# A change to a kernel

A Trainium2 kernel in raw Bass. Each change is traced through the code before it is run; then its result is given, and at the end why.

## The inputs

From the reference program:

~~~python
kernel_name = 'mk_lm_tower_d1_tok_ids512_r4_6e5a39'
~~~

The reference program's inputs, by name, type and shape:

~~~text
x: int32 [2, 1024]
mask_BS_i1_0: int32 [2, 1024]
itok_BS_0_999: int32 [2, 1024]
itok_BS_0_63: int32 [2, 1024]
mask_BS_i0_1: int32 [2, 1024]
mask_BS_b0_1: bool [2, 1024]
L0_tok_emb: float32 [128, 192]
L0_tok_Wq: float32 [2, 192, 192]
L0_tok_bq: float32 [2, 192]
L0_tok_Wk: float32 [2, 192, 192]
L0_tok_bk: float32 [2, 192]
L0_tok_Wv: float32 [2, 192, 192]
L0_tok_bv: float32 [2, 192]
L0_tok_Wo: float32 [2, 192, 192]
L0_tok_bo: float32 [2, 192]
L0_tok_W1: float32 [2, 768, 192]
L0_tok_b1: float32 [2, 768]
L0_tok_W2: float32 [2, 192, 768]
L0_tok_b2: float32 [2, 192]
L0_tok_g1: float32 [2, 192]
L0_tok_beta1: float32 [2, 192]
L0_tok_g2: float32 [2, 192]
L0_tok_beta2: float32 [2, 192]
L0_tok_gf: float32 [192]
L0_tok_betaf: float32 [192]
L0_tok_Wc: float32 [128, 192]
L0_tok_bc: float32 [128]
L0_attn_decay_logit: float32 [128]
L0_attn_W_out: float32 [128, 128]
L0_attn_b_out: float32 [128]
L0_attn_conv_w: float32 [128, 1, 5]
L0_attn_conv_b: float32 [128]
L0_attn_ln1_g: float32 [128]
L0_attn_ln1_b: float32 [128]
L0_attn_ln2_g: float32 [128]
L0_attn_ln2_b: float32 [128]
L0_attn_W1: float32 [256, 128]
L0_attn_b1: float32 [256]
L0_attn_W2: float32 [128, 256]
L0_attn_b2: float32 [128]
L0_ffn_Wg: float32 [128, 8]
L0_ffn_bg: float32 [8]
L0_ffn_W1: float32 [8, 128, 512]
L0_ffn_b1: float32 [8, 512]
L0_ffn_W2: float32 [8, 512, 128]
L0_ffn_b2: float32 [8, 128]
~~~

## The kernel

This version passes the check below. Parts that the changes do not touch are left out, as marked.

~~~python
from contextlib import ExitStack
import numpy as np
import concourse.bass as bass
from concourse import mybir
ALU = mybir.AluOpType
ACT = mybir.ActivationFunctionType
AX = mybir.AxisListType
F32 = mybir.dt.float32
BF16 = mybir.dt.bfloat16
F16 = mybir.dt.float16
I32 = mybir.dt.int32
U8 = mybir.dt.uint8
P = 128
B, T = 2, 1024
NB = T // P
CH = 512
NC = T // CH
BPC = CH // P
L, D, H, FF = 2, 192, 12, 768
DH = D // H
DLO, DHI = P, D - P
DM = 128
HID = 256
KC = 5
E, EH = 8, 512
EPS = 1e-5
# ... lines 27 to 40 left out
NT = (B * T + E * (P - 1)) // P
REGION = B * T + P
# ... lines 43 to 56 stand in the diff
ROW = U - LEAD
# ... lines 58 to 64 stand in the diff
        work_sems = []
        def sem(name, work=True):
            s = ctx.enter_context(nc.semaphore(name))
            if work:
                work_sems.append(s)
            return s
        ps = [ctx.enter_context(nc.psum_tensor(f"bank{i}", [P, CH], F32)) for i in range(8)]
# ... lines 72 to 92 left out
        idf = sb("idf", [P, P], F32)
# ... lines 94 to 96 left out
        colc = sb("colc", [P, 4], F32)
        bm = sb("bm", [P, D], F32)
        ones = sb("ones", [P, P], F32)
        onesb = sb("onesb", [P, P], BF16)
        epst = sb("epst", [P, 1], F32)
# ... lines 102 to 106 left out
        q0s = sb("q0s", [P, H, H], BF16)
# ... lines 108 to 128 left out
        cmv = sb("cmv", [P, 2, NB, 2], F32)
        cve = sb("cve", [P, 2, NB], F32)
        crs = sb("crs", [P, 2, NB], F32)
# ... lines 132 to 135 left out
        wos = sb("wos", [P, DM], F32)
        bo2s = sb("bo2s", [2, DM], F32)
        l12 = sb("l12", [P, 4], F32)
        aw1s = sb("aw1s", [P, HID], F32)
        ab1s = sb("ab1s", [P, 2], F32)
# ... lines 141 to 161 stand in the diff
                return layers.enter_context(nc.sbuf_tensor(name, shape, dt))
            stack = lsb("stack", [P, 2 * H, T], BF16)
# ... lines 164 to 167 left out
            hid = lsb("hid", [P, FF // P, CH], F32)
        h0 = sb("h0", [P, T], F32)
# ... lines 170 to 175 stand in the diff
            x1 = rsb("x1", T)
            st = rsb("st", T)
            d1 = rsb("d1", T)
# ... lines 179 to 198 stand in the diff
        pfull = hid[0:H, 0:4, :].rearrange("p (i a) b -> p i (a b)", i=2)
        padw = (ata[0:1, :], atb[0:1, :])
        arrive = sem("arrive", False)
        go = sem("go", False)
# ... lines 203 to 214 stand in the diff
        e_relu = sem("e_relu", False)
        ey_mm = sem("ey_mm", False)
        o_ready = sem("o_ready", False)
        dest_ready = sem("dest_ready", False)
        o_out = [sem(f"o_out{i}", False) for i in range(OBUF)]
# ... lines 220 to 280 left out
        z_ready = sem("z_ready")
        z_mm = sem("z_mm")
        ln_out = sem("ln_out")
# ... lines 284 to 289 left out
        c_rstd = sem("c_rstd")
# ... lines 291 to 293 left out
        lg_mm = sem("lg_mm")
        lg_sub = sem("lg_sub")
# ... lines 296 to 301 stand in the diff
        assert last - first + 1 == len(work_sems)
        ROUNDS = 1 + L + 1
        class Link:
            def __init__(self, eng, own):
                self.eng, self.own, self.count = eng, own, 0
            def link(self, ins):
                self.count += 1
                ins.then_inc(self.own, 1)
                self.eng.wait_ge(self.own, self.count)
# ... lines 311 to 316 left out
        class Stages:
            def __init__(self, eng):
                self.eng, self.count = eng, 0
            def meet(self):
                self.arrive()
                self.pass_()
# ... lines 323 to 325 left out
            def pass_(self):
                self.eng.wait_ge(stage, 4 * self.count)
# ... lines 328 to 338 left out
        def blk(n, k=1):
            return slice(n * P, (n + k) * P)
        def nat_bank(v):
            return ps[v % 4] if v < LEAD else ps[v % 2]
        def half(b):
            return slice(b * HH, (b + 1) * HH)
        consts = [
            (idf[:, :], ident), (bandf[:, :, :], band), (colc[:, :], cols), (embs[:, :], emb),
            (lfa[:, :], lnf[0:DLO, :]), (lfb[0:DHI, :], lnf[DLO:D, :]),
# ... lines 348 to 354 stand in the diff
        @block.sync
        def _(sp):
            def load_qkv(l):
                w = wqkv[bass.ds(l, 1), :, :].rearrange("o k n -> (o k) n")
# ... lines 359 to 377 left out
            with sp.Fori(0, B) as b:
                sp.dma_start(idsi, x[bass.ds(b, 1), :].to_broadcast([P, T])).then_inc(ids_in, 16)
                sp.dma_start(padu[:, :], pad[bass.ds(b, 1), :]).then_inc(pad_in, 16)
# ... lines 381 to 384 left out
                with sp.Fori(0, L) as l:
                    sp.dma_start(stack[R_BIAS:R_MAX, 0:H, :].rearrange("p h t -> p (h t)"), qrows).then_inc(rows_in, 16)
                    sp.dma_start(stack[R_MAX:K_ALL, H:2 * H, :].rearrange("p h t -> p (h t)"), krows).then_inc(rows_in, 16)
# ... lines 388 to 397 left out
                    load_qkv(1 - l)
# ... lines 399 to 435 stand in the diff
                                            pattern=[[1, D]], channel_multiplier=-DH))
            ch.link(nc.gpsimd.affine_select(out=bm[:, :], in_=bm[:, :], compare_op=ALU.is_ge, fill=0.0, base=DH - 1,
# ... lines 438 to 447 left out
            def rstd_of_half(j, w, c):
# ... lines 449 to 451 left out
                nc.gpsimd.tensor_tensor(crs[:, w, cb], cve[:, w, cb], colc[:, 3:4].to_broadcast([P, BPC]),
                                        ALU.pow).then_inc(c_rstd, 1)
            with pool.Fori(0, B) as b:
                end_round(pool, b * ROUNDS, True)
                with pool.Fori(0, L) as l:
# ... lines 457 to 459 left out
                    for s in range(U + 18):
                        u = s - 1
                        if 0 <= u < U and u % SHARE != SHARE - 1:
# ... lines 463 to 466 left out
                            nc.gpsimd.tensor_tensor(p2[:, u % RING, 0:w], p32[:, u % RING, 0:w], p1[:, u % RING, 0:w],
                                                    ALU.subtract).then_inc(p2_pool, 1)
                        n, r = divmod(s, H)
                        for g, at in ((0, 4), (1, 10)):
                            if r == at and n < NB:
# ... lines 472 to 478 left out
                                nc.gpsimd.tensor_tensor(
                                    pvt[:, g, 0, :, :], v0b[:, half(g), :],
                                    eg[:, n % 4, half(g)].unsqueeze(2).to_broadcast([P, HH, DH]),
                                    ALU.mult).then_inc(pvg_ready, 1)
# ... lines 483 to 492 left out
                for j in range(2 * NC):
                    rstd_of_half(j, *divmod(j, NC))
                sg.meet()
                for j in range(NB, 2 * NB):
                    rstd_of(j)
# ... lines 498 to 509 stand in the diff
            for i in range(NT):
                pool.wait_ge(dest_ready, i + 1)
                pool.wait_ge(o_ready, i + 1)
                nc.gpsimd.indirect_dma_start(
                    out=flat, out_offset=bass.IndirectOffsetOnAxis(ap=dest[:, i:i + 1], axis=0),
                    in_=ot[:, i % OBUF, :], in_offset=None, bounds_check=B * T - 1, oob_is_err=False).then_inc(o_out[i % OBUF], 16)
            for i in range(OBUF):
                pool.wait_ge(o_out[i], 16 * ((NT - 1 - i) // OBUF + 1))
        @block.scalar
        def _(act):
# ... lines 520 to 527 left out
            def norm_out(j, k, dst, gb):
                act.wait_ge(z_mm, j + 1)
# ... lines 530 to 532 left out
                ins.then_inc(ln_out, 1)
            def norm_out_d(n):
                act.wait_ge(z_mm, NB + n + 1)
                nc.scalar.activation(xn[:, 2 + n * P:2 + (n + 1) * P], ps[4 + n % 2][:, 0:P], ACT.Identity,
                                     bias=l12[:, 1:2], scale=l12[:, 0:1]).then_inc(ln_out, 1)
            with act.Fori(0, B) as b:
# ... lines 539 to 543 left out
                with act.Fori(0, L) as l:
                    sg.restart()
                    for n in range(NB):
                        act.wait_ge(qk_mm, n + 1)
                        nc.scalar.activation(nat[:, n, :, 0:DH],
                                             ps[n % 2][:, 0:2 * D].rearrange("p (h d) -> p h d", d=DH),
                                             ACT.Copy).then_inc(qk_p1, 1)
                        act.wait_ge(v_mm, n + 1)
                        nc.scalar.activation(vst[:, n, :, 0:DH],
                                             ps[2 + n % 2][:, 0:D].rearrange("p (h d) -> p h d", d=DH),
                                             ACT.Copy).then_inc(v_p1, 1)
# ... lines 555 to 557 left out
                        nc.scalar.activation(nat[:, n, H:2 * H, K_ROWS[1][0]:K_ROWS[1][0] + DH], r[:, H:2 * H, :],
                                             ACT.Copy).then_inc(qk_p2, 1)
                        act.wait_ge(v_res, n + 1)
                        nc.scalar.activation(vst[:, n, :, DH:2 * DH],
                                             resv[:, n % 2, :].rearrange("p (h d) -> p h d", d=DH),
                                             ACT.Copy).then_inc(v_p2, 1)
# ... lines 564 to 568 left out
                    for s in range(-LEAD, U + 18):
# ... lines 570 to 592 left out
                        if 0 <= s < U:
# ... lines 594 to 597 left out
                            nc.scalar.activation(p32[:, s % RING, 0:w], ps[2 + s % 3][:, 0:w], ACT.Exp).then_inc(p32_ready, 1)
                            nc.scalar.activation(p1[:, s % RING, 0:w], ps[2 + s % 3][:, 0:w], ACT.Exp).then_inc(p1_ready, 1)
                        for n in range(NB):
                            if s == H * (n + 1) + 9 + 1:
# ... lines 602 to 604 left out
                                nc.scalar.activation(atb[0:DHI, n * P + t0:(n + 1) * P],
                                                     ps[5][0:DHI, 2 * P + t0:3 * P], ACT.Copy).then_inc(at_copied, 1)
                    sg.meet()
                    act.wait_ge(wrest_in, 128)
                    for kind, i in SEQ_C:
# ... lines 610 to 614 left out
                        if kind == "hid":
                            act.wait_ge(h_mm, i + 1)
                            c, m = divmod(i, FF // P)
                            if c:
                                act.wait_ge(y_mm, NB + BPC)
                            nc.scalar.activation(hid[:, m, :], ps[6 + i % 2][:, :], ACT.Relu).then_inc(h_relu, 1)
# ... lines 621 to 626 left out
                nc.scalar.activation(dcol[:, 1:2], dcol[:, 0:1], ACT.Exp, scale=-1.0).then_inc(act_own, 1)
                sg.meet()
                for c in range(NC):
                    act.wait_ge(h_sums, c + 1)
                    nc.scalar.activation(h0[:, c * CH:(c + 1) * CH], ps[c][:, :], ACT.Copy).then_inc(h0_kept, 1)
# ... lines 632 to 634 left out
                for n in range(NB):
                    act.wait_ge(z_mm, 2 * NB + n + 1)
                    nc.scalar.activation(ht[:, blk(n)], ps[4 + n % 2][:, 0:P], ACT.Identity, bias=l12[:, 3:4],
                                         scale=l12[:, 2:3]).then_inc(ln_out, 1)
                sg.meet()
                for i in range(NC * 2):
                    c, m = divmod(i, 2)
                    act.wait_ge(g_mm, i + 1)
                    nc.scalar.activation(gl[:, m * T + c * CH:m * T + (c + 1) * CH], ps[6 + i % 2][:, :], ACT.Gelu,
                                         bias=ab1s[:, m:m + 1]).then_inc(g_ready, 1)
# ... lines 645 to 663 stand in the diff
            sg = Stages(dve)
# ... lines 665 to 670 stand in the diff
                if wait:
# ... lines 672 to 680 left out
            with dve.Fori(0, B) as b:
                ch.restart()
                dve.wait_ge(ids_in, 16)
                nc.vector.tensor_scalar(oneh, idsi, colc[:, 0:1], None, ALU.is_equal).then_inc(onehot_ready, 1)
# ... lines 685 to 692 left out
                with dve.Fori(0, L) as l:
# ... lines 694 to 696 left out
                    nc.vector.tensor_scalar(wqb[0:DHI + 1, 0:D], wqb[0:DHI + 1, 0:D], 0.25, None,
                                            ALU.mult).then_inc(glob_ready, 1)
                    for n in range(NB):
# ... lines 700 to 702 left out
                        nc.vector.tensor_tensor(r, heads(ps[n % 2][:, 0:2 * D]), nat[:, n, :, 0:DH],
                                                ALU.subtract).then_inc(qk_res, 1)
                        dve.wait_ge(v_p1, n + 1)
                        nc.vector.tensor_tensor(rv, heads(ps[2 + n % 2][:, 0:D]), vst[:, n, :, 0:DH],
                                                ALU.subtract).then_inc(v_res, 1)
# ... lines 708 to 865 left out
                for c in range(NC):
                    dve.wait_ge(c_rstd, c + 1)
# ... lines 868 to 871 left out
                for n in range(NB):
                    dve.wait_ge(c_rstd, NC + n // BPC + 1)
                    if n >= 2:
                        dve.wait_ge(z_mm, NB + n - 1)
                    c_normed(1, n, x1, zt[:, n % 2, 0:DM]).then_inc(z_ready, 1)
                sg.meet()
                ch.link(nc.vector.tensor_scalar(d1, xn[:, 2:2 + T], dcol[:, 2:3], None, ALU.mult))
                nc.vector.tensor_tensor_scan(st, dcol[:, 3:4].to_broadcast([P, T]), d1, 0.0, ALU.mult,
                                             ALU.add).then_inc(s_ready, 1)
                for k in range(NB + 1):
# ... lines 882 to 885 left out
                    if k >= 1:
                        n = k - 1
                        if n >= 2:
                            dve.wait_ge(z_mm, 2 * NB + n - 1)
                        normed(NB + n, x1[:, blk(n)], zt[:, n % 2, 0:DM]).then_inc(z_ready, 1)
                sg.meet()
                for c in range(NC):
# ... lines 893 to 895 left out
                    ch.link(nc.vector.tensor_tensor(trow[:, c * BPC:(c + 1) * BPC, DM:2 * DM],
                                                    h0[:, cs].rearrange("p (n m) -> p n m", m=DM),
                                                    x1[:, cs].rearrange("p (n m) -> p n m", m=DM), ALU.add))
                    for n in range(c * BPC, (c + 1) * BPC):
                        ins = nc.vector.bn_stats(cst[:, n, :], trow[:, n, DM:2 * DM])
                    ch.link(ins)
# ... lines 902 to 994 stand in the diff
                                                   xt[:, k % XBUF, DM:2 * DM], ALU.mult, ALU.add).then_inc(o_ready, 1)
        @block.tensor
        def _(pe):
# ... lines 998 to 1002 left out
            def ln_transpose(j, zc, width):
                pe.wait_ge(z_ready, zc + 1)
                if zc >= 2:
                    pe.wait_ge(ln_out, zc - 1)
# ... lines 1007 to 1010 left out
                ins.then_inc(z_mm, 1)
            with pe.Fori(0, B) as b:
# ... lines 1013 to 1190 left out
                for n in range(NB + 2):
                    if n < NB:
                        if n >= 4:
                            pe.wait_ge(z_ready, n - 3)
                        mm(ps[n % 4][:, 0:P], xa[:, blk(n)], idf[:, :], start=True, stop=True)
                        mm(ps[n % 4][:, P:D], xb[0:DHI, blk(n)], idf[0:DHI, 0:DHI], start=True, stop=True).then_inc(y_mm, 1)
# ... lines 1197 to 1214 left out
                for n in range(NB + 2):
                    if n < NB:
                        y = ps[n % 4][:, 0:DM]
                        if n >= 4:
                            pe.wait_ge(z_ready, 2 * NB + n - 3)
                            convolve(n)
                        mm(y, st[:, blk(n)], wos[:, :], start=False, stop=False)
                        mm(y, ones[0:2, :], bo2s[:, :], start=False, stop=True).then_inc(y_mm, 1)
# ... lines 1223 to 1231 left out
                for n in range(NB):
                    c = n // BPC
                    if n % BPC == 0:
                        pe.wait_ge(g_ready, 2 * (c + 1))
                    y = ps[c][:, blk(n % BPC)]
                    for m in range(2):
                        mm(y, gl[:, m * T + n * P:m * T + (n + 1) * P], aw2s[:, m, :], start=m == 0, stop=False)
# ... lines 1239 to 1264 stand in the diff
                if 1 <= i <= NT:
                    k = i - 1
# ... lines 1267 to 1274 stand in the diff
                    e = pe.value_load(toi[0:1, 0, k:k + 1], min_val=0, max_val=E - 1)
                    pe.wait_ge(e_relu, k + 1)
# ... lines 1277 to 1281 left out
                    ins.then_inc(ey_mm, 1)
# ... lines 1283 to 1308 left out
def kernel(**inputs):
# ... lines 1310 to 1320 left out
        return _np.concatenate([w, r], axis=1)
    def row(v):
        return v.reshape(1, -1)
    def columns(*vs):
        return _np.stack(vs, axis=-1)
# ... lines 1326 to 1328 left out
    cols = _np.zeros((P, 4), _np.float32)
    cols[:, 0] = _np.arange(P)
    cols[0:NPIECE, 1] = 1.0
    cols[R_FULL:R_MAX, 2] = 1.0
# ... lines 1333 to 1345 stand in the diff
        "w2": _np.transpose(g[t + "W2"], (0, 2, 1)),
        "rw": _np.stack([_np.concatenate([eye, g[t + "b2"][l][None, :]]) for l in range(L)]),
# ... lines 1348 to 1350 left out
        "ident": _np.eye(P, dtype=_np.float32), "band": _np.stack([low, high], axis=1), "cols": cols,
        "decay": g[a + "decay_logit"].reshape(-1, 1), "convw": g[a + "conv_w"].reshape(DM, KC),
        "wout": g[a + "W_out"].T, "bo2": _np.stack([g[a + "b_out"], g[a + "conv_b"]]),
        "ln12": columns(*(g[a + n] for n in ("ln1_g", "ln1_b", "ln2_g", "ln2_b"))),
# ... lines 1355 to 1362 stand in the diff
    nc = _bacc.Bacc("TRN2", target_bir_lowering=False, num_devices=1)
    held, args = {}, []
    for name, v in arrays.items():
        v = _np.ascontiguousarray(v)
# ... lines 1367 to 1373 left out
~~~

## The check

Each version is built for the chip and then run in the instruction-level simulator with its race detector on. The run must end, and the outputs must be finite and agree with the reference within bounds. A version can fail by a data race, a semaphore race, a deadlock, NaN or inf, wrong values, a read of memory that it has not written, or a refusal by the build. The simulator fills memory that was never written with NaN and refuses most reads of bytes that still belong to an earlier tile. The race detector takes semaphore waits and drains, with what follows from them, as order. Queue order serves between TensorE's matmuls and transposes, except in the row-tile case below; on another engine it does not order a compute instruction's write after an earlier compute instruction's read, whatever the distance. It also counts as data races, when nothing orders them, two engines on one PSUM bank and 32-partition quadrant, reads included; two matmuls from different row tiles of one tiling mode into one bank and quadrant; and two Pool instructions in which different Q7 cores both read or both write the same 16 partitions, the cores being counted from each operand's start partition. A wait on an engine's compute instruction covers its earlier compute instructions. Most reads of SBUF or PSUM bytes last written under another tensor's name are refused, padding included.

## Change 1, to the kernel above

~~~diff
--- before.py
+++ after.py
@@ -43,14 +43,15 @@
 ROWS = E * REGION
 RW = 2 * DM + 2
 NO_TOKEN = float(1 << 30)
-XBUF, OBUF = 4, 4
-RT_BEFORE, RT_BASE = 0, P
-RT_AGAIN = RT_BASE + E
-RT_STARTS = RT_AGAIN + E * NB
+XBUF, WBUF, OBUF = 4, 3, 4
+WB = EH + EH // P + DM
+RT_BASE = 0
+RT_STARTS = RT_BASE + E
 RT_TILE = RT_STARTS + B * NB
 RT_E = RT_TILE + NT
 RT_TOKEN = RT_E + E
-RT_WIDTH = RT_TOKEN + NB
+RT_PREFER = RT_TOKEN + NB
+RT_WIDTH = RT_PREFER + E
 SHARE = 6
 RING = 6
 U = NB * H
@@ -58,7 +59,7 @@
 def window(n):
     return [m for m in (n - 1, n, n + 1) if 0 <= m < NB]
 def program(nc, x, pad, emb, wqkv, wo, w1, w2, rw, lnl, lnf, wc, ident, band, cols, decay, convw, wout, bo2,
-            ln12, aw1, ab1, aw2, ab2, wg, bg, mw1, mb1, mw2, mb2, route, qrows, krows, out):
+            ln12, aw1, ab1, aw2, ab2, wg, bg, mwb, mw2, mb2, route, earlier, qrows, krows, out):
     with ExitStack() as ctx:
         def sb(name, shape, dt):
             return ctx.enter_context(nc.sbuf_tensor(name, shape, dt))
@@ -141,21 +142,23 @@
         aw2s = sb("aw2s", [P, 2, DM], F32)
         ab2s = sb("ab2s", [1, DM], F32)
         wgs = sb("wgs", [P, E], F32)
-        bgs = sb("bgs", [1, E], F32)
+        bgs = sb("bgs", [P, E], F32)
         rts = sb("rts", [P, RT_WIDTH], F32)
-        before = rts[:, RT_BEFORE:RT_BEFORE + P]
         base_of = rts[:, RT_BASE:RT_BASE + E]
-        again = rts[:, RT_AGAIN:RT_AGAIN + E * NB]
         starts = rts[:, RT_STARTS:RT_STARTS + B * NB]
         tile_no = rts[:, RT_TILE:RT_TILE + NT]
         e_no = rts[:, RT_E:RT_E + E]
         token = rts[:, RT_TOKEN:RT_TOKEN + NB]
-        gt = sb("gt", [P, 6, NB, E], F32)
-        gs = sb("gs", [P, 4, NB], F32)
-        seen = sb("seen", [P, E], F32)
-        rk = sb("rk", [P, 4, E * NB], F32)
+        prefer = rts[:, RT_PREFER:RT_PREFER + E]
+        before = sb("before", [P, P], BF16)
+        gt = sb("gt", [P, 5, NB, E], F32)
+        gs = sb("gs", [P, 3, NB], F32)
+        selb = sb("selb", [P, NB + 1, E], BF16)
+        rnk = sb("rnk", [P, 2, NB, E], F32)
+        seenb = sb("seenb", [P, E], F32)
         slotf = sb("slotf", [P, NB], F32)
         slot = sb("slot", [P, NB], I32)
+        zrow = sb("zrow", [P, RW], F32)
         xn = sb("xn", [P, T + KC - 1], F32)
         with ExitStack() as layers:
             def lsb(name, shape, dt):
@@ -170,6 +173,12 @@
         xm = sb("xm", [P, T], F32)
         trow = sb("trow", [P, NB, RW], F32)
         mw2s = sb("mw2s", [P, E, EH // P, DM], F32)
+        mwbs = sb("mwbs", [P, E, WB], F32)
+        tiles = sb("tiles", [P, 5, E], F32)
+        tmp = sb("tmp", [P, NT * E], F32)
+        tof = sb("tof", [P, 5, NT], F32)
+        toi = sb("toi", [P, 3, NT], I32)
+        tail = sb("tail", [P, E], I32)
         with ExitStack() as retention:
             def rsb(name, width):
                 return retention.enter_context(nc.sbuf_tensor(name, [P, width], F32))[:, :]
@@ -179,20 +188,12 @@
             gl = rsb("gl", 2 * T)
             ht = rsb("ht", T)
         xt = sb("xt", [P, XBUF, RW], F32)
-        w1t = sb("w1t", [P, XBUF, EH], F32)
-        b1t = sb("b1t", [P, XBUF, EH // P], F32)
-        b2t = sb("b2t", [P, XBUF, DM], F32)
+        wt = sb("wt", [P, WBUF, WB], F32)
         xtt = sb("xtt", [P, 2, P], F32)
         eht = sb("eht", [P, 2, EH // P, P], F32)
         yt = sb("yt", [P, 2, DM], F32)
         ot = sb("ot", [P, OBUF, DM], F32)
-        tiles = sb("tiles", [P, 4, E], F32)
-        tmp = sb("tmp", [P, NT * E], F32)
-        tof = sb("tof", [P, 5, NT], F32)
-        toi = sb("toi", [P, 3, NT], I32)
         dest = sb("dest", [P, NT], I32)
-        tail = sb("tail", [P, E], I32)
-        zrow = sb("zrow", [P, RW], F32)
         xs = nc.dram_tensor("xs", [ROWS, RW], F32, kind="Internal").ap()
         idsi = hid[:, 0:2, :].rearrange("p a b -> p (a b)").bitcast(I32)
         oneh = hid[:, 2:4, :].rearrange("p a b -> p (a b)")
@@ -203,12 +204,9 @@
         spare = sem("spare", False)
         const_in = sem("const_in", False)
         setup = sem("setup", False)
-        scattered = sem("scattered", False)
-        table_ready = sem("table_ready", False)
-        tail_ready = sem("tail_ready", False)
-        tail_out = sem("tail_out", False)
         moe_own = sem("moe_own", False)
         xt_in = [sem(f"xt_in{i}", False) for i in range(XBUF)]
+        w_copied = sem("w_copied", False)
         xt_mm = sem("xt_mm", False)
         xt_copied = sem("xt_copied", False)
         e_mm = sem("e_mm", False)
@@ -296,6 +294,9 @@
         lg_exp = sem("lg_exp")
         sel_ready = sem("sel_ready")
         rank_mm = sem("rank_mm")
+        scattered = sem("scattered")
+        tail_ready = sem("tail_ready")
+        tail_out = sem("tail_out")
         slot_ready = sem("slot_ready")
         mw_in = sem("mw_in")
         first, last = min(s.num for s in work_sems), max(s.num for s in work_sems)
@@ -348,7 +349,7 @@
             (wca[:, :], wc[0:DLO, :]), (wcb[0:DHI + 1, :], wc[DLO:D + 1, :]),
             (dcol[:, 0:1], decay), (cw[:, :], convw), (wos[:, :], wout), (bo2s[:, :], bo2),
             (l12[:, :], ln12), (aw1s[:, :], aw1), (ab1s[:, :], ab1), (aw2s[:, :, :], aw2), (ab2s[:, :], ab2),
-            (wgs[:, :], wg), (bgs[:, :], bg), (rts[:, :], route),
+            (wgs[:, :], wg), (bgs[:, :], bg.to_broadcast([P, E])), (rts[:, :], route), (before[:, :], earlier),
         ]
         early = 10
         block = ctx.enter_context(nc.Block())
@@ -399,37 +400,31 @@
                     sp.wait_ge(wqkv_in, 32)
                     sp.wait_ge(wrest_in, 128)
                     end_round(sp, b * ROUNDS + 1 + l)
+                sp.dma_start(mwbs[:, :, 0:EH + EH // P], mwb).then_inc(mw_in, 16)
                 sp.dma_start(mw2s[:, :, :, :], mw2).then_inc(mw_in, 16)
-                sp.wait_ge(mw_in, 16)
+                sp.dma_start(mwbs[:, :, EH + EH // P:WB], mb2.unsqueeze(0).to_broadcast([P, E, DM])).then_inc(mw_in, 16)
+                sp.wait_ge(mw_in, 48)
+                sp.wait_ge(tail_ready, 1)
+                for e in range(E):
+                    row = sp.value_load(tail[0:1, e:e + 1], min_val=0, max_val=ROWS - P)
+                    sp.dma_start(xs[bass.ds(row, P), :], zrow[:, :]).then_inc(tail_out, 16)
+                sp.wait_ge(tail_out, 16 * E)
+                sp.wait_ge(scattered, 16 * NB)
                 end_round(sp, b * ROUNDS + 1 + L)
-            sp.wait_ge(tail_ready, 1)
-            for e in range(E):
-                row = sp.value_load(tail[0:1, e:e + 1], min_val=0, max_val=ROWS - P)
-                sp.dma_start(xs[bass.ds(row, P), :], zrow[:, :]).then_inc(tail_out, 16)
-            sp.wait_ge(tail_out, 16 * E)
-            sp.wait_ge(scattered, 16 * B * NB)
-            sp.wait_ge(table_ready, 1)
             for i in range(NT):
-                e = sp.value_load(toi[0:1, 0, i:i + 1], min_val=0, max_val=E - 1)
                 row = sp.value_load(toi[0:1, 1, i:i + 1], min_val=0, max_val=ROWS - P)
                 if i >= XBUF:
                     sp.wait_ge(xt_mm, i - XBUF + 1)
-                    sp.wait_ge(e_relu, i - XBUF + 1)
                     sp.wait_ge(o_ready, i - XBUF + 1)
                     sp.wait_ge(dest_ready, i - XBUF + 1)
                 sp.dma_start(xt[:, i % XBUF, :], xs[bass.ds(row, P), :]).then_inc(xt_in[i % XBUF], 16)
-                sp.dma_start(w1t[:, i % XBUF, :],
-                             mw1[bass.ds(e, 1), :, :].rearrange("o k n -> (o k) n")).then_inc(xt_in[i % XBUF], 16)
-                sp.dma_start(b1t[:, i % XBUF, :],
-                             mb1[bass.ds(e, 1), :, :].rearrange("o k n -> (o k) n")).then_inc(xt_in[i % XBUF], 16)
-                sp.dma_start(b2t[:, i % XBUF, :],
-                             mb2[bass.ds(e, 1), :].to_broadcast([P, DM])).then_inc(xt_in[i % XBUF], 16)
         @block.gpsimd
         def _(pool):
             ch = Link(pool, pool_own)
             sg = Stages(pool)
             for t, value in ((xb[DHI:DHI + 1, :], 1.0), (atb[DHI:DHI + 1, :], 1.0), (ones[:, :], 1.0), (onesb[:, :], 1.0),
-                             (q0s[:, :, :], 0.0), (epst[:, :], EPS), (xn[:, :], 0.0), (bm[:, :], 1.0), (seen[:, :], 0.0),
+                             (q0s[:, :, :], 0.0), (epst[:, :], EPS), (xn[:, :], 0.0), (bm[:, :], 1.0), (zrow[:, :], 0.0),
+                             (selb[:, :, :], 0.0),
                              (vst[:, :, :, 3 * DH:VW], 1.0)):
                 ch.link(nc.gpsimd.memset(t, value))
             ch.link(nc.gpsimd.affine_select(out=bm[:, :], in_=bm[:, :], compare_op=ALU.is_ge, fill=0.0, base=0,
@@ -498,12 +493,12 @@
                 sg.meet()
                 for c in range(NC):
                     rstd_of_half(2 * NC + c, 0, c)
-                sg.meet()
-                pool.wait_ge(slot_ready, 1)
-                for n in range(NB):
-                    nc.gpsimd.indirect_dma_start(
-                        out=xs[:, :], out_offset=bass.IndirectOffsetOnAxis(ap=slot[:, n:n + 1], axis=0),
-                        in_=trow[:, n, :], in_offset=None).then_inc(scattered, 16)
+                for c in range(NC):
+                    pool.wait_ge(slot_ready, c + 1)
+                    for n in range(c * BPC, (c + 1) * BPC):
+                        nc.gpsimd.indirect_dma_start(
+                            out=xs[:, :], out_offset=bass.IndirectOffsetOnAxis(ap=slot[:, n:n + 1], axis=0),
+                            in_=trow[:, n, :], in_offset=None).then_inc(scattered, 16)
                 sg.meet()
                 end_round(pool, b * ROUNDS + 1 + L, True)
             flat = out.rearrange("b t m -> (b t) m")
@@ -645,19 +640,27 @@
                 for n in range(NB):
                     act.wait_ge(z_mm, 3 * NB + n + 1)
                     nc.scalar.activation(xm[:, blk(n)], ps[4 + n % 2][:, 0:P], ACT.Copy).then_inc(ln_out, 1)
-                sg.meet()
-                act.wait_ge(lg_sub, 1)
-                nc.scalar.activation(gt[:, 2, :, :], gt[:, 1, :, :], ACT.Exp).then_inc(lg_exp, 1)
+                for c in range(NC):
+                    act.wait_ge(lg_sub, c + 1)
+                    hb = slice(c * BPC, (c + 1) * BPC)
+                    nc.scalar.activation(gt[:, 2, hb, :], gt[:, 1, hb, :], ACT.Exp).then_inc(lg_exp, 1)
                 sg.meet()
                 end_round(act, b * ROUNDS + 1 + L)
-            for i in range(NT):
-                act.wait_ge(e_mm, i + 1)
-                if i >= 2:
-                    act.wait_ge(ey_mm, i - 1)
-                for m in range(EH // P):
-                    ins = nc.scalar.activation(eht[:, i % 2, m, :], ps[2 + i % 2][:, blk(m)], ACT.Relu,
-                                               bias=b1t[:, i % XBUF, m:m + 1])
-                ins.then_inc(e_relu, 1)
+            for i in range(NT + 1):
+                if i < NT:
+                    act.wait_ge(xt_mm, i + 1)
+                    if i >= 2:
+                        act.wait_ge(e_mm, i - 1)
+                    nc.scalar.activation(xtt[:, i % 2, :], ps[i % 2][:, 0:P], ACT.Copy).then_inc(xt_copied, 1)
+                if i >= 1:
+                    k = i - 1
+                    act.wait_ge(e_mm, k + 1)
+                    if k >= 2:
+                        act.wait_ge(ey_mm, k - 1)
+                    for m in range(EH // P):
+                        ins = nc.scalar.activation(eht[:, k % 2, m, :], ps[2 + k % 2][:, blk(m)], ACT.Relu,
+                                                   bias=wt[:, k % WBUF, EH + m:EH + m + 1])
+                    ins.then_inc(e_relu, 1)
         @block.vector
         def _(dve):
             ch = Link(dve, dve_own)
@@ -665,6 +668,7 @@
             dve.wait_ge(const_in, 16 * len(consts))
             for k in range(KC):
                 nc.vector.tensor_scalar(diag[:, k, :], idf[:, :], cw[:, k:k + 1], None, ALU.mult)
+            nc.vector.tensor_copy(seenb[:, :], base_of)
             dve.drain().then_inc(setup, 1)
             dve.wait_ge(setup, 5)
             def stats(j, src, wait=True):
@@ -902,93 +906,92 @@
                     for n in range(c * BPC, (c + 1) * BPC):
                         ins = nc.vector.bn_aggr(cmv[:, 0, n, :], cst[:, n, :])
                     ins.then_inc(c_stats, 1)
-                for n in range(NB):
-                    dve.wait_ge(c_rstd, 2 * NC + n // BPC + 1)
-                    nc.vector.tensor_scalar(trow[:, n, 0:DM], trow[:, n, DM:2 * DM], cmv[:, 0, n, 0:1], crs[:, 0, n:n + 1],
-                                            ALU.subtract, ALU.mult).then_inc(z_ready, 1)
-                sg.meet()
-                dve.wait_ge(lg_mm, 1)
-                ch.link(nc.vector.tensor_copy(gt[:, 0, :, :], ps[0][:, 0:NB * E].rearrange("p (n e) -> p n e", e=E)))
-                ch.link(nc.vector.tensor_reduce(gs[:, 0, :], gt[:, 0, :, :], AX.X, ALU.max))
-                top = gs[:, 0, :].unsqueeze(2).to_broadcast([P, NB, E])
-                nc.vector.tensor_tensor(gt[:, 1, :, :], gt[:, 0, :, :], top, ALU.subtract).then_inc(lg_sub, 1)
-                ch.link(nc.vector.tensor_tensor(gt[:, 3, :, :], gt[:, 0, :, :], top, ALU.is_equal))
-                for e in range(E):
-                    ins = nc.vector.tensor_scalar(gt[:, 4, :, e], gt[:, 3, :, e], float(E - e), None, ALU.mult)
-                ch.link(ins)
-                ch.link(nc.vector.tensor_reduce(gs[:, 1, :], gt[:, 4, :, :], AX.X, ALU.max))
-                nc.vector.tensor_tensor(gt[:, 5, :, :], gt[:, 4, :, :],
-                                        gs[:, 1, :].unsqueeze(2).to_broadcast([P, NB, E]), ALU.is_equal).then_inc(sel_ready, 1)
-                by_e = "p (e n) -> p e n"
+                    dve.wait_ge(c_rstd, 2 * NC + c + 1)
+                    for n in range(c * BPC, (c + 1) * BPC):
+                        nc.vector.tensor_scalar(trow[:, n, 0:DM], trow[:, n, DM:2 * DM], cmv[:, 0, n, 0:1],
+                                                crs[:, 0, n:n + 1], ALU.subtract, ALU.mult).then_inc(z_ready, 1)
                 nc.vector.tensor_copy(trow[:, :, 2 * DM + 1].bitcast(I32), token)
-                dve.wait_ge(lg_exp, 1)
-                ch.link(nc.vector.tensor_reduce(gs[:, 2, :], gt[:, 2, :, :], AX.X, ALU.add))
-                nc.vector.reciprocal(trow[:, :, 2 * DM], gs[:, 2, :])
-                dve.wait_ge(rank_mm, 1)
-                inside = ps[1][:, 0:NB * E].rearrange("p (n e) -> p e n", e=E)
-                counts = ps[1][:, NB * E:2 * NB * E].rearrange("p (n e) -> p e n", e=E)
-                cnt, cum, at = (rk[:, i, :].rearrange(by_e, n=NB) for i in range(3))
-                ch.link(nc.vector.tensor_copy(cnt, counts))
-                ch.link(nc.vector.tensor_tensor(rk[:, 3, 0:E], cnt[:, :, 0], seen[:, :], ALU.add))
-                ch.link(nc.vector.tensor_tensor(at, inside, cnt, ALU.subtract))
-                ch.link(nc.vector.tensor_copy(cnt[:, :, 0], rk[:, 3, 0:E]))
-                ch.link(nc.vector.tensor_tensor_scan(rk[:, 1, :], again, rk[:, 0, :], 0.0, ALU.mult, ALU.add))
-                ch.link(nc.vector.tensor_tensor(at, at, cum, ALU.add))
-                ch.link(nc.vector.tensor_tensor(at, at, base_of.unsqueeze(2).to_broadcast([P, E, NB]), ALU.add))
-                ch.link(nc.vector.tensor_tensor(at, at, gt[:, 5, :, :].rearrange("p n e -> p e n"), ALU.mult))
-                ch.link(nc.vector.tensor_reduce(slotf[:, :], rk[:, 2, :].rearrange("p (e n) -> p n e", n=NB), AX.X, ALU.add))
-                nc.vector.tensor_copy(seen[:, :], cum[:, :, NB - 1])
                 nc.vector.tensor_scalar(token, token, float(T), None, ALU.add)
-                nc.vector.tensor_copy(slot[:, :], slotf[:, :]).then_inc(slot_ready, 1)
-                sg.meet()
+                def each(t):
+                    return t.unsqueeze(1).to_broadcast([P, BPC, E])
+                for c in range(NC):
+                    hb = slice(c * BPC, (c + 1) * BPC)
+                    g = [gt[:, i, hb, :] for i in range(5)]
+                    dve.wait_ge(lg_mm, c + 1)
+                    ch.link(nc.vector.tensor_tensor(
+                        g[0], ps[2 + c][:, 0:BPC * E].rearrange("p (n e) -> p n e", e=E), each(bgs[:, :]),
+                        ALU.add))
+                    ch.link(nc.vector.tensor_reduce(gs[:, 0, hb], g[0], AX.X, ALU.max))
+                    top = gs[:, 0, hb].unsqueeze(2).to_broadcast([P, BPC, E])
+                    ch.link(nc.vector.tensor_tensor(g[3], g[0], top, ALU.is_equal))
+                    ch.link(nc.vector.tensor_tensor(g[4], g[3], each(prefer), ALU.mult))
+                    ch.link(nc.vector.tensor_reduce(gs[:, 1, hb], g[4], AX.X, ALU.max))
+                    nc.vector.tensor_tensor(selb[:, hb, :], g[4], gs[:, 1, hb].unsqueeze(2).to_broadcast([P, BPC, E]),
+                                            ALU.is_equal).then_inc(sel_ready, 1)
+                    nc.vector.tensor_tensor(g[1], g[0], top, ALU.subtract).then_inc(lg_sub, 1)
+                    dve.wait_ge(lg_exp, c + 1)
+                    ch.link(nc.vector.tensor_reduce(gs[:, 2, hb], g[2], AX.X, ALU.add))
+                    nc.vector.reciprocal(trow[:, hb, 2 * DM], gs[:, 2, hb])
+                    dve.wait_ge(rank_mm, c + 1)
+                    ch.link(nc.vector.tensor_tensor(
+                        rnk[:, 0, hb, :], ps[6 + c][:, 0:BPC * E].rearrange("p (n e) -> p n e", e=E),
+                        each(seenb[:, :]), ALU.add))
+                    ch.link(nc.vector.tensor_tensor(rnk[:, 1, hb, :], rnk[:, 0, hb, :], selb[:, hb, :], ALU.mult))
+                    ch.link(nc.vector.tensor_reduce(slotf[:, hb], rnk[:, 1, hb, :], AX.X, ALU.add))
+                    nc.vector.tensor_copy(slot[:, hb], slotf[:, hb]).then_inc(slot_ready, 1)
+                ch.link(nc.vector.tensor_tensor(seenb[:, :], ps[6 + NC - 1][:, BPC * E:(BPC + 1) * E], seenb[:, :], ALU.add))
+                nc.vector.tensor_copy(tail[:, :], seenb[:, :]).then_inc(tail_ready, 1)
+                ch.link(nc.vector.tensor_tensor(tiles[:, 4, :], seenb[:, :], base_of, ALU.subtract))
+                count = tiles[:, 4, :]
+                over = tmp[:, 0:E * B * NB].rearrange("p (e k) -> p e k", e=E)
+                ch.link(nc.vector.tensor_tensor(over, count.unsqueeze(2).to_broadcast([P, E, B * NB]),
+                                                starts.unsqueeze(1).to_broadcast([P, E, B * NB]), ALU.is_gt))
+                ch.link(nc.vector.tensor_reduce(tiles[:, 0, :], over, AX.X, ALU.add))
+                ch.link(nc.vector.memset(tiles[:, 3, :], 1.0))
+                ch.link(nc.vector.tensor_tensor_scan(tiles[:, 1, :], tiles[:, 3, :], tiles[:, 0, :], 0.0, ALU.mult, ALU.add))
+                ch.link(nc.vector.tensor_tensor(tiles[:, 2, :], tiles[:, 1, :], tiles[:, 0, :], ALU.subtract))
+                by_tile = tmp[:, :].rearrange("p (i e) -> p i e", e=E)
+                def each_tile(t):
+                    return t.unsqueeze(2).to_broadcast([P, NT, E])
+                def each_e(t):
+                    return t.unsqueeze(1).to_broadcast([P, NT, E])
+                ch.link(nc.vector.tensor_scalar(tof[:, 1, :], tile_no, tiles[:, 1, E - 1:E], None, ALU.min))
+                ch.link(nc.vector.tensor_tensor(by_tile, each_tile(tof[:, 1, :]), each_e(tiles[:, 1, :]), ALU.is_gt))
+                ch.link(nc.vector.tensor_reduce(tof[:, 0, :], by_tile, AX.X, ALU.add))
+                ch.link(nc.vector.tensor_copy(toi[:, 0, :], tof[:, 0, :]))
+                ch.link(nc.vector.tensor_tensor(by_tile, each_tile(tof[:, 0, :]), each_e(e_no), ALU.is_equal))
+                ch.link(nc.vector.tensor_tensor(by_tile, by_tile, each_e(tiles[:, 2, :]), ALU.mult))
+                ch.link(nc.vector.tensor_reduce(tof[:, 4, :], by_tile, AX.X, ALU.add))
+                ch.link(nc.vector.tensor_tensor(tof[:, 1, :], tof[:, 1, :], tof[:, 4, :], ALU.subtract))
+                ch.link(nc.vector.tensor_scalar(tof[:, 1, :], tof[:, 1, :], -1.0, float(P), ALU.add, ALU.mult))
+                ch.link(nc.vector.scalar_tensor_tensor(tof[:, 2, :], tof[:, 0, :], float(REGION), tof[:, 1, :], ALU.mult,
+                                                       ALU.add))
+                ch.link(nc.vector.tensor_copy(toi[:, 1, :], tof[:, 2, :]))
+                ch.link(nc.vector.tensor_tensor(by_tile, each_tile(tof[:, 0, :]), each_e(e_no), ALU.is_equal))
+                ch.link(nc.vector.tensor_tensor(by_tile, by_tile, each_e(count), ALU.mult))
+                ch.link(nc.vector.tensor_reduce(tof[:, 3, :], by_tile, AX.X, ALU.add))
+                ch.link(nc.vector.tensor_tensor(tof[:, 4, :], tile_no, tof[:, 4, :], ALU.subtract))
+                ch.link(nc.vector.tensor_scalar(tof[:, 4, :], tof[:, 4, :], -1.0, float(P), ALU.add, ALU.mult))
+                ch.link(nc.vector.tensor_tensor(tof[:, 3, :], tof[:, 3, :], tof[:, 4, :], ALU.subtract))
+                ch.link(nc.vector.tensor_scalar(tof[:, 3, :], tof[:, 3, :], colc[:, 0:1], NO_TOKEN, ALU.is_le, ALU.mult))
+                nc.vector.tensor_copy(toi[:, 2, :], tof[:, 3, :])
                 end_round(dve, b * ROUNDS + 1 + L)
             mo = Link(dve, moe_own)
-            mo.link(nc.vector.memset(zrow[:, :], 0.0))
-            mo.link(nc.vector.tensor_tensor(tiles[:, 3, :], seen[:, :], base_of, ALU.add))
-            nc.vector.tensor_copy(tail[:, :], tiles[:, 3, :]).then_inc(tail_ready, 1)
-            over = tmp[:, 0:E * B * NB].rearrange("p (e k) -> p e k", e=E)
-            mo.link(nc.vector.tensor_tensor(over, seen[:, :].unsqueeze(2).to_broadcast([P, E, B * NB]),
-                                            starts.unsqueeze(1).to_broadcast([P, E, B * NB]), ALU.is_gt))
-            mo.link(nc.vector.tensor_reduce(tiles[:, 0, :], over, AX.X, ALU.add))
-            mo.link(nc.vector.memset(tiles[:, 3, :], 1.0))
-            mo.link(nc.vector.tensor_tensor_scan(tiles[:, 1, :], tiles[:, 3, :], tiles[:, 0, :], 0.0, ALU.mult, ALU.add))
-            mo.link(nc.vector.tensor_tensor(tiles[:, 2, :], tiles[:, 1, :], tiles[:, 0, :], ALU.subtract))
-            by_tile = tmp[:, :].rearrange("p (i e) -> p i e", e=E)
-            def each_tile(t):
-                return t.unsqueeze(2).to_broadcast([P, NT, E])
-            def each_e(t):
-                return t.unsqueeze(1).to_broadcast([P, NT, E])
-            mo.link(nc.vector.tensor_scalar(tof[:, 1, :], tile_no, tiles[:, 1, E - 1:E], None, ALU.min))
-            mo.link(nc.vector.tensor_tensor(by_tile, each_tile(tof[:, 1, :]), each_e(tiles[:, 1, :]), ALU.is_gt))
-            mo.link(nc.vector.tensor_reduce(tof[:, 0, :], by_tile, AX.X, ALU.add))
-            mo.link(nc.vector.tensor_copy(toi[:, 0, :], tof[:, 0, :]))
-            mo.link(nc.vector.tensor_tensor(by_tile, each_tile(tof[:, 0, :]), each_e(e_no), ALU.is_equal))
-            mo.link(nc.vector.tensor_tensor(by_tile, by_tile, each_e(tiles[:, 2, :]), ALU.mult))
-            mo.link(nc.vector.tensor_reduce(tof[:, 4, :], by_tile, AX.X, ALU.add))
-            mo.link(nc.vector.tensor_tensor(tof[:, 1, :], tof[:, 1, :], tof[:, 4, :], ALU.subtract))
-            mo.link(nc.vector.tensor_scalar(tof[:, 1, :], tof[:, 1, :], -1.0, float(P), ALU.add, ALU.mult))
-            mo.link(nc.vector.scalar_tensor_tensor(tof[:, 2, :], tof[:, 0, :], float(REGION), tof[:, 1, :], ALU.mult, ALU.add))
-            nc.vector.tensor_copy(toi[:, 1, :], tof[:, 2, :]).then_inc(table_ready, 1)
-            mo.link(nc.vector.tensor_tensor(by_tile, each_tile(tof[:, 0, :]), each_e(e_no), ALU.is_equal))
-            mo.link(nc.vector.tensor_tensor(by_tile, by_tile, each_e(seen[:, :]), ALU.mult))
-            mo.link(nc.vector.tensor_reduce(tof[:, 3, :], by_tile, AX.X, ALU.add))
-            mo.link(nc.vector.tensor_tensor(tof[:, 4, :], tile_no, tof[:, 4, :], ALU.subtract))
-            mo.link(nc.vector.tensor_scalar(tof[:, 4, :], tof[:, 4, :], -1.0, float(P), ALU.add, ALU.mult))
-            mo.link(nc.vector.tensor_tensor(tof[:, 3, :], tof[:, 3, :], tof[:, 4, :], ALU.subtract))
-            mo.link(nc.vector.tensor_scalar(tof[:, 3, :], tof[:, 3, :], colc[:, 0:1], NO_TOKEN, ALU.is_le, ALU.mult))
-            mo.link(nc.vector.tensor_copy(toi[:, 2, :], tof[:, 3, :]))
-            for i in range(NT + 1):
+            for i in range(NT + 2):
                 if i < NT:
+                    e = dve.value_load(toi[0:1, 0, i:i + 1], min_val=0, max_val=E - 1)
+                    if i >= WBUF:
+                        dve.wait_ge(e_relu, i - WBUF + 1)
+                    nc.vector.tensor_copy(wt[:, i % WBUF, :],
+                                          mwbs[:, bass.ds(e, 1), :].rearrange("p o n -> p (o n)")).then_inc(w_copied, 1)
                     dve.wait_ge(xt_mm, i + 1)
-                    if i >= 2:
-                        dve.wait_ge(e_mm, i - 1)
-                    nc.vector.tensor_copy(xtt[:, i % 2, :], ps[i % 2][:, 0:P]).then_inc(xt_copied, 1)
                     nc.vector.tensor_tensor(dest[:, i:i + 1], xt[:, i % XBUF, RW - 1:RW].bitcast(I32), toi[:, 2, i:i + 1],
                                             ALU.bitwise_or).then_inc(dest_ready, 1)
-                if i >= 1:
-                    k = i - 1
+                if i >= 2:
+                    k = i - 2
                     dve.wait_ge(ey_mm, k + 1)
-                    mo.link(nc.vector.tensor_tensor(yt[:, k % 2, :], ps[4 + k % 2][:, 0:DM], b2t[:, k % XBUF, :], ALU.add))
+                    mo.link(nc.vector.tensor_tensor(yt[:, k % 2, :], ps[4 + k % 2][:, 0:DM], wt[:, k % WBUF, WB - DM:WB],
+                                                    ALU.add))
                     if k >= OBUF:
                         dve.wait_ge(o_out[k % OBUF], 16 * (k // OBUF))
                     nc.vector.scalar_tensor_tensor(ot[:, k % OBUF, :], yt[:, k % 2, :], xt[:, k % XBUF, 2 * DM:2 * DM + 1],
@@ -1239,26 +1242,35 @@
                     ins = mm(y, ones[0:1, :], ab2s[:, :], start=False, stop=True)
                     if n % BPC == BPC - 1:
                         ins.then_inc(mlp_mm, 1)
-                for n in range(NB):
-                    pe.wait_ge(z_ready, 3 * NB + n + 1)
-                    if n >= 2:
-                        pe.wait_ge(ln_out, 3 * NB + n - 1)
-                    nc.tensor.transpose(ps[4 + n % 2][:, 0:P], trow[:, n, 0:DM], idf[:, :]).then_inc(z_mm, 1)
-                sg.meet()
-                for n in range(NB):
-                    mm(ps[0][:, n * E:(n + 1) * E], xm[:, blk(n)], wgs[:, :], start=True, stop=False)
-                    ins = mm(ps[0][:, n * E:(n + 1) * E], ones[0:1, :], bgs[:, :], start=False, stop=True)
-                ins.then_inc(lg_mm, 1)
-                pe.wait_ge(sel_ready, 1)
-                sel = gt[:, 5, :, :].rearrange("p n e -> p (n e)")
-                mm(ps[1][:, 0:NB * E], before, sel, start=True, stop=True)
-                mm(ps[1][:, NB * E:2 * NB * E], ones[:, :], sel, start=True, stop=True).then_inc(rank_mm, 1)
+                for n in range(NB + 1):
+                    if n < NB:
+                        pe.wait_ge(z_ready, 3 * NB + n + 1)
+                        if n >= 2:
+                            pe.wait_ge(ln_out, 3 * NB + n - 1)
+                        nc.tensor.transpose(ps[4 + n % 2][:, 0:P], trow[:, n, 0:DM], idf[:, :]).then_inc(z_mm, 1)
+                    if n >= 1:
+                        k = n - 1
+                        pe.wait_ge(ln_out, 3 * NB + k + 1)
+                        ins = mm(ps[2 + k // BPC][:, (k % BPC) * E:(k % BPC + 1) * E], xm[:, blk(k)], wgs[:, :], start=True, stop=True)
+                        if k % BPC == BPC - 1:
+                            ins.then_inc(lg_mm, 1)
+                def groups(c, a, z):
+                    return ps[6 + c][:, (a - c * BPC) * E:(z - c * BPC) * E]
+                def again(m, k):
+                    return selb[:, m:m + 1, :].to_broadcast([P, k, E])
+                for c in range(NC):
+                    pe.wait_ge(sel_ready, c + 1)
+                    a, z = c * BPC, (c + 1) * BPC + c
+                    ins = mm(groups(c, a, z), before[:, :], selb[:, a:z, :].rearrange("p n e -> p (n e)"), start=True, stop=False)
+                    for m in range(z - 1):
+                        lo = max(m + 1, a)
+                        ins = mm(groups(c, lo, z), onesb[:, :], again(m, z - lo), start=False, stop=m == z - 2)
+                    ins.then_inc(rank_mm, 1)
                 sg.meet()
                 end_round(pe, b * ROUNDS + 1 + L)
-            pe.wait_ge(table_ready, 1)
             for i in range(NT + 2):
                 if i < NT:
-                    pe.wait_ge(xt_in[i % XBUF], 64 * (i // XBUF + 1))
+                    pe.wait_ge(xt_in[i % XBUF], 16 * (i // XBUF + 1))
                     if i >= 2:
                         pe.wait_ge(xt_copied, i - 1)
                     nc.tensor.transpose(ps[i % 2][:, 0:P], xt[:, i % XBUF, 0:DM], idf[:, :]).then_inc(xt_mm, 1)
@@ -1267,8 +1279,9 @@
                     pe.wait_ge(xt_copied, k + 1)
                     if k >= 2:
                         pe.wait_ge(e_relu, k - 1)
+                    pe.wait_ge(w_copied, k + 1)
                     for m in range(EH // P):
-                        ins = mm(ps[2 + k % 2][:, blk(m)], w1t[:, k % XBUF, blk(m)], xtt[:, k % 2, :], start=True, stop=True)
+                        ins = mm(ps[2 + k % 2][:, blk(m)], wt[:, k % WBUF, blk(m)], xtt[:, k % 2, :], start=True, stop=True)
                     ins.then_inc(e_mm, 1)
                 if i >= 2:
                     k = i - 2
@@ -1333,13 +1346,12 @@
     cols[:, 3] = -0.5
     eye = _np.eye(D, dtype=_np.float32)
     route = _np.zeros((P, RT_WIDTH), _np.float32)
-    route[:, RT_BEFORE:RT_BEFORE + P] = p < q
     route[:, RT_BASE:RT_BASE + E] = REGION * _np.arange(E)
-    route[:, RT_AGAIN:RT_AGAIN + E * NB] = _np.arange(E * NB) % NB != 0
     route[:, RT_STARTS:RT_STARTS + B * NB] = P * _np.arange(B * NB)
     route[:, RT_TILE:RT_TILE + NT] = _np.arange(1, NT + 1)
     route[:, RT_E:RT_E + E] = _np.arange(E)
     route[:, RT_TOKEN:RT_TOKEN + NB] = P * _np.arange(NB)[None, :] + _np.arange(P)[:, None]
+    route[:, RT_PREFER:RT_PREFER + E] = E - _np.arange(E)
     arrays = {
         "x": g["x"], "pad": g["mask_BS_b0_1"].view(_np.int32), "emb": g[t + "emb"],
         "wqkv": cat(["Wq", "Wk", "Wv"], ["bq", "bk", "bv"]), "wo": cat(["Wo"], ["bo"]), "w1": cat(["W1"], ["b1"]),
@@ -1355,8 +1367,9 @@
         "aw1": g[a + "W1"].T, "ab1": g[a + "b1"].reshape(2, P).T,
         "aw2": g[a + "W2"].T.reshape(2, P, DM).transpose(1, 0, 2), "ab2": row(g[a + "b2"]),
         "wg": g[f + "Wg"], "bg": row(g[f + "bg"]),
-        "mw1": g[f + "W1"], "mb1": g[f + "b1"].reshape(E, EH // P, P).transpose(0, 2, 1),
+        "mwb": _np.concatenate([g[f + "W1"].transpose(1, 0, 2), g[f + "b1"].reshape(E, EH // P, P).transpose(2, 0, 1)], axis=2),
         "mw2": g[f + "W2"].reshape(E, EH // P, P, DM).transpose(2, 0, 1, 3), "mb2": g[f + "b2"], "route": route,
+        "earlier": (p < q).astype(_mybir.dt.np(_mybir.dt.bfloat16)),
         "qrows": _np.repeat([[1], [1], [0], [0]], H * T, axis=1).astype(_mybir.dt.np(_mybir.dt.bfloat16)),
         "krows": _np.ones((3, H * T), _mybir.dt.np(_mybir.dt.bfloat16)),
     }
~~~

### Trace

1. Hunks in order.
- Constants: `WBUF=3`, `WB=EH+EH//P+DM`=644, the `RT_*` offsets.
- Signature: `mwb` and `earlier` replace `mw1`, `mb1`.
- Buffers: `selb`, `rnk`, `seenb`, `zrow`, `before` become permanent. `mwbs`, `tiles`, `tmp`, `tof`, `toi`, `tail` move to the area after `layers`. `wt` replaces `w1t`, `b1t`, `b2t`.
- Semaphores: `w_copied` is new, `table_ready` goes, and `scattered`, `tail_ready`, `tail_out` become work semaphores.
- Constants list: `bg` broadcast, `before`.
- sync: three `mw_in` loads, and the tail writes move into the round.
- Pool: setup memsets, one `sg.meet()` removed, scatter by half.
- Scalar: one `sg.meet()` removed, exp by half, the `xtt` copy added.
- Vector: `seenb` start value, routing by half, tile table in the round, two `sg.meet()` removed, final loop.
- Tensor: logits in `ps[2+c]`, ranks in `ps[6+c]`, one `sg.meet()` removed, waits of the final loop.
- Host arrays follow.

2. Work semaphores. `assert last - first + 1 == len(work_sems)` needs contiguous numbers. The three moved ones are created between `rank_mm` and `slot_ready`, all as work semaphores, so the range stays contiguous.

3. Rank arithmetic. For c=0, a=0 and z=4. The first matmul writes `ps[6][:,0:32]` with start, then m=0,1,2 add onto groups 1..3, 2..3, 3, with stop at m=2. For c=1, a=4 and z=9, so 40 columns. m=0..3 add to groups 4..8, m=4..7 to m+1..8, with stop at m=7=z-2. Group 8 of `selb` stays zero from the Pool memset, so its column holds the total counts. `seenb` starts at `base_of`, so ranks already carry the base; `seenb + total` is the next start. The values are right. Each PSUM group has one `start` in its own bank, and both operands are bf16.

4. Tail. `tail = seenb`; its largest value is 7·2176+2048=17280=`ROWS - P`. The zero rows start at base+count and the scattered rows lie below, so they are disjoint inside a batch. In b=1 the scatter overwrites zeros of b=0; `sp.wait_ge(tail_out, 16 * E)` stands before `end_round`, which closes that.

5. Scatter by half. Pool waits `slot_ready` 1, then 2. The gate reciprocal and token copy come earlier on Vector than the `slot` copy, and a wait on one instruction covers its earlier ones. `scattered` reaches 128 per round, matching `16 * NB`.

6. Final loop slots. `wt[:, i%3]` is rewritten at i≥3 after `e_relu` ≥ i-2, so tile i-3 is through its relu, and its matmul precedes that. The bias of tile i-3 is read by Vector at its own trip i-1, where `mo.link` waits for it. `xt` carries one DMA per slot: 16·(i//4+1) fits. Sync's wait on `o_ready` i-3 protects the gate column. PE transposes tile 0, Scalar copies it, Vector copies weights, PE multiplies: no cycle in trips 0, 1, 2. At i=3 Vector needs `e_relu` 1, which depends on `w_copied` 1 only.

7. Do the moved reads have owners? `toi` is written in the round and read after it; `mwbs` is fully loaded by the first and third DMAs (516 columns, then 128 to 644), with `mw_in` 48 awaited. `zrow` and `selb` are set at start-up outside the reused area. These close. The exact space sum cannot be formed from the printed lines.

8. Vector neighbours. `tensor_copy(trow[:, :, 2 * DM + 1].bitcast(I32), token)` reads `token`; the next instruction is `tensor_scalar(token, token, float(T), ...)`, which writes it. Formerly several `ch.link` waits stood between. Does something order them now? Nothing does; queue order on Vector does not cover a write after an earlier read under the check's rule. This is an exposed pair. The second instruction also reads `token` itself in place, so whether the detector still compares against the older read depends on its bookkeeping.

9. Barriers, counted one engine at a time. `meet` calls `arrive` then `pass_`, and `pass_` is `self.eng.wait_ge(stage, 4 * self.count)`: four participants, Pool, Scalar, Vector, Tensor. The body of `arrive` is left out. In the last round the old tail end had these meets:
- Scalar: one after the `xm` copies, one after the exp.
- Pool: one after `rstd_of_half(2 * NC + c, 0, c)`, one after the scatters.
- Tensor: one after the transposes, one after the rank matmuls.
- Vector: one after the `z_ready` loop, one after `slot_ready`.
That is two each.

10. The new tail end: Scalar drops the first and keeps the context line `sg.meet()` before `end_round(act, ...)`. Pool drops the first and keeps the one after the scatters. Tensor drops the first and keeps the one after `ins.then_inc(rank_mm, 1)`. Vector has both as minus lines. Its added lines run from the routing loop through `nc.vector.tensor_copy(toi[:, 2, :], tof[:, 3, :])` straight to `end_round(dve, ...)`, with no `meet` or `arrive`. Is a replacement added elsewhere on Vector? Its other hunk adds only the `seenb` copy. So the counts are 1, 1, 1 and 0.

11. Numbers in b=0. Let the count before the final meet be k on all four, `stage` = 4k. Scalar, Tensor and Pool arrive, giving 4k+3, and each waits for 4k+4. Vector finishes the table and goes into `end_round`, which is left out. The old code had both a `meet` and `end_round` there, so `end_round` did not supply the `stage` arrival, otherwise the old total would have been exceeded. The three engines never reach their own `end_round`, so the round cannot close for Vector or sync either. Every schedule stops here.

12. Does Vector itself get as far as that? `lg_mm`, `lg_exp` and `rank_mm` reach 1 and 2 before any of the others' final meets, so yes. Scalar passes `lg_sub` 2 and then blocks.

13. Weighing. The missing fourth arrival is certain on every schedule of the first batch. The `token` pair runs earlier and is unordered by the stated rule, so a race report is the strong rival, weakened by the in-place read. The forecast is a hang at the last stage barrier of the first batch.

Verdict before the run: it deadlocks (chance of passing: 4 in 100).

### Result

The version deadlocked.

~~~text
DeadlockException: Deadlock detected!
simulate(): machine quiescent with 5 timeline(s) still parked — deadlock:
  The program has branches, so an instruction said to be still to come may never run.
  Core 0: PL is stuck at I-1267 (Drain, just before kernel.py:336): stage (Sem122) is 15 and must be >= 16. ACT I-1543 (Drain, just before kernel.py:584) adds 1 on each pass of its loop, and ACT is stuck in that loop at I-2189; 26 more instructions would add to it.
  Core 0: SP is stuck at I-344 (EventSemaphore): arrive (Sem100) is 17 and must be >= 20. PL I-766 (Drain, just before kernel.py:336) adds 1 on each pass of its loop, and PL is stuck in that loop at I-1267; 14 more instructions would add to it.
  Core 0: PE is stuck at I-6767 (Drain, just after kernel.py:1267): stage (Sem122) is 15 and must be >= 16. PL I-784 (Drain, just before kernel.py:462) adds 1 on each pass of its loop, and PL is stuck in that loop at I-1267; 26 more instructions would add to it.
  Core 0: ACT is stuck at I-2189 (Drain, just after kernel.py:646): stage (Sem122) is 15 and must be >= 16. PL I-784 (Drain, just before kernel.py:462) adds 1 on each pass of its loop, and PL is stuck in that loop at I-1267; 26 more instructions would add to it.
  Core 0: DVE is stuck at I-3651 (EventSemaphore, just after kernel.py:977): arrive (Sem100) is 17 and must be >= 20. PL I-766 (Drain, just before kernel.py:336) adds 1 on each pass of its loop, and PL is stuck in that loop at I-1267; 14 more instructions would add to it.
~~~

## Trying a fix

Steps 10 and 11 found it: `stage` stands at 15 of 16 for PL, ACT and PE, while DVE waits in the round's end with `arrive` at 17 of 20. Vector must supply the fourth meeting after its table. Step 8's `token` pair needs a link too.

~~~diff
--- before.py
+++ after.py
@@ -911,5 +911,5 @@
                         nc.vector.tensor_scalar(trow[:, n, 0:DM], trow[:, n, DM:2 * DM], cmv[:, 0, n, 0:1],
                                                 crs[:, 0, n:n + 1], ALU.subtract, ALU.mult).then_inc(z_ready, 1)
-                nc.vector.tensor_copy(trow[:, :, 2 * DM + 1].bitcast(I32), token)
+                ch.link(nc.vector.tensor_copy(trow[:, :, 2 * DM + 1].bitcast(I32), token))
                 nc.vector.tensor_scalar(token, token, float(T), None, ALU.add)
                 def each(t):
@@ -976,4 +976,5 @@
                 ch.link(nc.vector.tensor_scalar(tof[:, 3, :], tof[:, 3, :], colc[:, 0:1], NO_TOKEN, ALU.is_le, ALU.mult))
                 nc.vector.tensor_copy(toi[:, 2, :], tof[:, 3, :])
+                sg.meet()
                 end_round(dve, b * ROUNDS + 1 + L)
             mo = Link(dve, moe_own)
~~~

Vector's arrival makes `stage` 16, so Pool, Scalar and Tensor go on to their round ends and `arrive` can reach 20. Nothing that Vector awaits before this meeting comes after another engine's meeting, so no cycle arises. The link orders the write of `token` after its read. The risk is a second fault in batch 1 or the final loop, which the hang hid; the printed waits there close, so a pass is more likely. Chance of passing: 77 in 100.

The patched version failed with a semaphore race.

~~~text
SemaphoreRace: Pool (I-1265) drains, which waits for semaphore $202 scattered to reach 256, the software DGE's count for the DMAs it queued on it, but the semaphore is at 128 after being decremented or cleared without a dma_reset: on hardware Pool is still waiting (dma_reset the semaphore before clearing it).
~~~

### A second try, on top of the first

The first fault is gone: the run passes the meeting and goes on into batch 1, where a fault that the hang hid now shows. The message concerns Pool's drain. Pool queues NB = 8 indirect DMAs a batch with `then_inc(scattered, 16)`, so the software DGE expects 128, then 256. Change 1 made `scattered` a work semaphore, and the work semaphores are likely cleared in the left-out end of a round. Batch 1 therefore counts from 0 and stops at 128. The repair must leave `scattered` uncleared, as `o_out` is, so it goes back among the semaphores made with `False`, outside the work range. The per-batch wait `16 * NB` would then be too weak in batch 1. One wait for `16 * B * NB` after the loop, before the `xt` loads, serves, since Pool's own drain covers each batch's scatters.

~~~diff
--- before.py
+++ after.py
@@ -206,4 +206,5 @@
         setup = sem("setup", False)
         moe_own = sem("moe_own", False)
+        scattered = sem("scattered", False)
         xt_in = [sem(f"xt_in{i}", False) for i in range(XBUF)]
         w_copied = sem("w_copied", False)
@@ -295,5 +296,4 @@
         sel_ready = sem("sel_ready")
         rank_mm = sem("rank_mm")
-        scattered = sem("scattered")
         tail_ready = sem("tail_ready")
         tail_out = sem("tail_out")
@@ -410,6 +410,6 @@
                     sp.dma_start(xs[bass.ds(row, P), :], zrow[:, :]).then_inc(tail_out, 16)
                 sp.wait_ge(tail_out, 16 * E)
-                sp.wait_ge(scattered, 16 * NB)
                 end_round(sp, b * ROUNDS + 1 + L)
+            sp.wait_ge(scattered, 16 * B * NB)
             for i in range(NT):
                 row = sp.value_load(toi[0:1, 1, i:i + 1], min_val=0, max_val=ROWS - P)
~~~

With no clear between batches the count runs to 256, which is what Pool's drain expects and what sync awaits before it reads `xs`. The semaphore numbers stay contiguous, since one work semaphore leaves and the non-work group lies before the range. `trow` and `slot` are rewritten in batch 1 only after Pool's drain at the meeting. The remaining risk is the final loop, which the earlier faults hid; its printed waits close. Chance of passing: 82 in 100.

The patched version passed the check.

The run confirms the fourth arrival and the uncleared `scattered` together; the patched version was not run on a chip. The patch cures both faults. It gives up the place of `scattered` in the round, and Vector keeps one meeting. That meeting need not come after the table, as the first try says: one before the table, after the `slot` copies, would supply the same arrival, though that was not run. Nor must `scattered` stay uncleared, as the second try says: the message also names a `dma_reset` before the clear, which was not tried. The link on `token` was never tested alone, so "needs a link too" is not proven. That the work semaphores are cleared at a round's end was inferred from left-out lines.

## Why change 1 failed

The deciding rule is the code's own: `pass_` waits for `4 * self.count`, so every `sg.meet()` needs all four engines. Before the change each engine had two meets at the tail of the round, and the tallies agreed. A chip would hang as well: the debugging page of the Trainium skill names unsatisfiable semaphore waits as a cause of hangs.

The second fault has another rule, given by the message of the first try: the software DGE keeps its own count for the DMAs queued on a semaphore, and a plain clear does not reset it. Such a semaphore cannot just be cleared between batches: it can be left to grow over the batches or get a `dma_reset` before it is cleared. Before the change `scattered` was made with `False`, and sync waited once, after the loop, for the total of both batches. By the message, Pool would keep waiting on hardware.

The trace in hindsight. Steps 9 to 11 decided the first fault, and step 12 held.

The second fault was missed. Step 2 tested the move of `scattered` only for contiguous numbers, and step 5 only for the total of one round. Neither asked what a clear between batches does to the DGE's count.

Step 6 is false where it says `e_relu` 1 "depends on `w_copied` 1 only": it also needs `e_mm` 1, which needs `xt_copied` 1, and Scalar first waits for `xt_mm` 2. No cycle follows.

Step 11 inferred what the left-out `end_round` and `arrive` do; the result bears the inference out. The `token` pair of step 8, called "the strong rival" in step 13, drew no report before the deadlock. The patched version links it, and no run tested the link alone. Whether a chip is safe without it is not settled.

To carry over. When a change removes calls to a barrier that waits for a fixed number of arrivals per count, tally the remaining calls on each participating engine separately, and compare the tallies before looking at any data hazard. When it moves a semaphore into a group that is cleared, check which queue increments it and whether that queue keeps a count of its own.
